# Middle stage feed-forward and linear layers regrouped into whole-stage phases, with a new score lead in attention

A Trainium2 kernel in raw Bass, reviewed for correctness before it was run.

## The reference

~~~python
import numpy as np
import jax
import jax.numpy as jnp
def _softmax(x, axis=-1):
    return jax.nn.softmax(x, axis=axis)
def _gelu(x):
    return jax.nn.gelu(x, approximate=True)
def _silu(x):
    return jax.nn.silu(x)
def _sigmoid(x):
    return jax.nn.sigmoid(x)
def _layernorm(x, axis=-1, eps=1e-05):
    m = jnp.mean(x, axis=axis, keepdims=True)
    v = jnp.var(x, axis=axis, keepdims=True)
    return (x - m) / jnp.sqrt(v + eps)
def _scatter_add(tgt, idx, src, axis=0):
    return tgt.at[idx].add(src)
def _segment_sum(src, seg, n):
    return jax.ops.segment_sum(src, seg, n)
kernel_name = 'mk_seq_postln_d2_jaxref_r8_32e182'
def setup_inputs(seed: int=0):
    np.random.seed(seed)
    _w = jnp.asarray
    def _L0_attn_setup():
        import jax, jax.numpy as jnp
        import numpy as np
        B, S, D, H = (2, 256, 128, 16)
        HD = D // H
        FF = 512
        NUM_ITERS = 8
        DT = 0.1
        LN_EPS = 1e-05
        def _ln(x, g, b):
            m = jnp.mean(x, axis=-1, keepdims=True)
            v = jnp.var(x, axis=-1, keepdims=True)
            return (x - m) * jax.lax.rsqrt(v + LN_EPS) * g + b
        def _forward(x, qkv_w, qkv_b, out_w, out_b, g_attn, b_attn, g1, b1, g2, b2, w_ctx, w_x, b_inl, ff_w1, ff_b1, ff_w2, ff_b2):
            b, s, d = x.shape
            xn = _ln(x, g_attn, b_attn)
            qkv = (xn @ qkv_w + qkv_b).reshape(b, s, 3, H, HD)
            qkv = jnp.transpose(qkv, (2, 0, 3, 1, 4))
            q, k, v = (qkv[0], qkv[1], qkv[2])
            scores = jnp.einsum('bhqd,bhkd->bhqk', q, k) / np.sqrt(HD).astype(np.float32)
            causal = jnp.triu(jnp.ones((s, s), dtype=bool), 1)
            scores = jnp.where(causal[None, None], -jnp.inf, scores)
            attn_w = jax.nn.softmax(scores, axis=-1)
            attn = jnp.einsum('bhqk,bhkd->bhqd', attn_w, v)
            attn = jnp.transpose(attn, (0, 2, 1, 3)).reshape(b, s, d)
            attn = attn @ out_w + out_b
            x = x + attn
            ctx = attn.reshape(b * s, d)
            xs = _ln(x, g1, b1).reshape(b * s, d)
            vs = jnp.zeros_like(xs)
            def step(carry, _):
                xs, vs = carry
                u = jnp.tanh(ctx @ w_ctx + xs @ w_x + b_inl)
                vn = vs + DT * (u - xs - vs)
                xn_ = xs + DT * vn
                return ((xn_, vn), None)
            (xs, vs), _ = jax.lax.scan(step, (xs, vs), None, length=NUM_ITERS)
            x = x + xs.reshape(b, s, d)
            h = _ln(x, g2, b2)
            h = jax.nn.gelu(h @ ff_w1 + ff_b1, approximate=False)
            x = x + (h @ ff_w2 + ff_b2)
            return x
        key = jax.random.key(seed)
        ks = jax.random.split(key, 16)
        def xav(k, shape):
            lim = np.sqrt(6.0 / (shape[0] + shape[1]))
            return jax.random.uniform(k, shape, minval=-lim, maxval=lim, dtype=jnp.float32)
        return {'x': jax.random.normal(ks[0], (B, S, D), dtype=jnp.float32), 'qkv_w': xav(ks[1], (D, 3 * D)), 'qkv_b': jnp.zeros((3 * D,), jnp.float32), 'out_w': xav(ks[2], (D, D)), 'out_b': jnp.zeros((D,), jnp.float32), 'g_attn': jnp.ones((D,), jnp.float32), 'b_attn': jnp.zeros((D,), jnp.float32), 'g1': jnp.ones((D,), jnp.float32), 'b1': jnp.zeros((D,), jnp.float32), 'g2': jnp.ones((D,), jnp.float32), 'b2': jnp.zeros((D,), jnp.float32), 'w_ctx': xav(ks[3], (D, D)), 'w_x': xav(ks[4], (D, D)), 'b_inl': jnp.zeros((D,), jnp.float32), 'ff_w1': xav(ks[5], (D, FF)), 'ff_b1': jnp.zeros((FF,), jnp.float32), 'ff_w2': xav(ks[6], (FF, D)), 'ff_b2': jnp.zeros((D,), jnp.float32)}
    _L0_attn_in = _L0_attn_setup()
    def _L0_ffn_setup():
        import jax, jax.numpy as jnp
        import numpy as np
        R = 64
        key = jax.random.key(seed)
        k1, k2, k3 = jax.random.split(key, 3)
        B, S, D_IN, D_OUT = (8, 512, 128, 128)
        x = jax.random.normal(k1, (B, S, D_IN), dtype=jnp.float32)
        weight = jax.random.normal(k2, (D_OUT, D_IN), dtype=jnp.float32) * (1.0 / np.sqrt(D_IN))
        disha = jax.random.normal(k3, (R, D_OUT), dtype=jnp.float32) * 0.01
        return {'x': x, 'weight': weight, 'disha': disha}
    _L0_ffn_in = _L0_ffn_setup()
    def _L1_attn_setup():
        import jax, jax.numpy as jnp
        import numpy as np
        B, S, E, H = (4, 256, 128, 16)
        HD = E // H
        key = jax.random.key(seed)
        ks = jax.random.split(key, 5)
        scale = 1.0 / np.sqrt(E)
        x = jax.random.normal(ks[0], (B, S, E), dtype=jnp.float32)
        Wqkv = jax.random.uniform(ks[1], (E, 3 * E), dtype=jnp.float32, minval=-scale, maxval=scale)
        bqkv = jax.random.uniform(ks[2], (3 * E,), dtype=jnp.float32, minval=-scale, maxval=scale)
        Wout = jax.random.uniform(ks[3], (E, E), dtype=jnp.float32, minval=-scale, maxval=scale)
        bout = jax.random.uniform(ks[4], (E,), dtype=jnp.float32, minval=-scale, maxval=scale)
        return {'x': x, 'Wqkv': Wqkv, 'bqkv': bqkv, 'Wout': Wout, 'bout': bout}
    _L1_attn_in = _L1_attn_setup()
    def _L1_ffn_setup():
        import jax, jax.numpy as jnp
        import numpy as np
        HIDDEN = 128
        INTER = 512
        key = jax.random.key(seed)
        k1, k2, k3, k4, k5 = jax.random.split(key, 5)
        hidden_states = jax.random.normal(k1, (4, 256, HIDDEN), dtype=jnp.float32)
        W1 = jax.random.normal(k2, (HIDDEN, INTER), dtype=jnp.float32) * (1.0 / np.sqrt(HIDDEN))
        b1 = jax.random.normal(k3, (INTER,), dtype=jnp.float32) * 0.02
        W2 = jax.random.normal(k4, (INTER, HIDDEN), dtype=jnp.float32) * (1.0 / np.sqrt(INTER))
        b2 = jax.random.normal(k5, (HIDDEN,), dtype=jnp.float32) * 0.02
        return {'hidden_states': hidden_states, 'W1': W1, 'b1': b1, 'W2': W2, 'b2': b2}
    _L1_ffn_in = _L1_ffn_setup()
    _d = {'L0_attn_x': _L0_attn_in['x'], 'L0_attn_qkv_w': _L0_attn_in['qkv_w'], 'L0_attn_qkv_b': _L0_attn_in['qkv_b'], 'L0_attn_out_w': _L0_attn_in['out_w'], 'L0_attn_out_b': _L0_attn_in['out_b'], 'L0_attn_g_attn': _L0_attn_in['g_attn'], 'L0_attn_b_attn': _L0_attn_in['b_attn'], 'L0_attn_g1': _L0_attn_in['g1'], 'L0_attn_b1': _L0_attn_in['b1'], 'L0_attn_g2': _L0_attn_in['g2'], 'L0_attn_b2': _L0_attn_in['b2'], 'L0_attn_w_ctx': _L0_attn_in['w_ctx'], 'L0_attn_w_x': _L0_attn_in['w_x'], 'L0_attn_b_inl': _L0_attn_in['b_inl'], 'L0_attn_ff_w1': _L0_attn_in['ff_w1'], 'L0_attn_ff_b1': _L0_attn_in['ff_b1'], 'L0_attn_ff_w2': _L0_attn_in['ff_w2'], 'L0_attn_ff_b2': _L0_attn_in['ff_b2'], 'L0_ffn_weight': _L0_ffn_in['weight'], 'L0_ffn_disha': _L0_ffn_in['disha'], 'L1_attn_Wqkv': _L1_attn_in['Wqkv'], 'L1_attn_bqkv': _L1_attn_in['bqkv'], 'L1_attn_Wout': _L1_attn_in['Wout'], 'L1_attn_bout': _L1_attn_in['bout'], 'L1_ffn_W1': _L1_ffn_in['W1'], 'L1_ffn_b1': _L1_ffn_in['b1'], 'L1_ffn_W2': _L1_ffn_in['W2'], 'L1_ffn_b2': _L1_ffn_in['b2']}
    _x0 = _d['L0_attn_x']
    _d['L0_attn_x'] = jax.random.normal(jax.random.fold_in(jax.random.key(seed), 1), (4, 1024, 128), dtype=_x0.dtype)
    del _x0
    return _d
def reference(L0_attn_x, L0_attn_qkv_w, L0_attn_qkv_b, L0_attn_out_w, L0_attn_out_b, L0_attn_g_attn, L0_attn_b_attn, L0_attn_g1, L0_attn_b1, L0_attn_g2, L0_attn_b2, L0_attn_w_ctx, L0_attn_w_x, L0_attn_b_inl, L0_attn_ff_w1, L0_attn_ff_b1, L0_attn_ff_w2, L0_attn_ff_b2, L0_ffn_weight, L0_ffn_disha, L1_attn_Wqkv, L1_attn_bqkv, L1_attn_Wout, L1_attn_bout, L1_ffn_W1, L1_ffn_b1, L1_ffn_W2, L1_ffn_b2):
    def _L0_attn_ref(x, qkv_w, qkv_b, out_w, out_b, g_attn, b_attn, g1, b1, g2, b2, w_ctx, w_x, b_inl, ff_w1, ff_b1, ff_w2, ff_b2):
        import jax, jax.numpy as jnp
        import numpy as np
        B, S, D, H = (2, 256, 128, 16)
        HD = D // H
        FF = 512
        NUM_ITERS = 8
        DT = 0.1
        LN_EPS = 1e-05
        def _ln(x, g, b):
            m = jnp.mean(x, axis=-1, keepdims=True)
            v = jnp.var(x, axis=-1, keepdims=True)
            return (x - m) * jax.lax.rsqrt(v + LN_EPS) * g + b
        def _forward(x, qkv_w, qkv_b, out_w, out_b, g_attn, b_attn, g1, b1, g2, b2, w_ctx, w_x, b_inl, ff_w1, ff_b1, ff_w2, ff_b2):
            b, s, d = x.shape
            xn = _ln(x, g_attn, b_attn)
            qkv = (xn @ qkv_w + qkv_b).reshape(b, s, 3, H, HD)
            qkv = jnp.transpose(qkv, (2, 0, 3, 1, 4))
            q, k, v = (qkv[0], qkv[1], qkv[2])
            scores = jnp.einsum('bhqd,bhkd->bhqk', q, k) / np.sqrt(HD).astype(np.float32)
            causal = jnp.triu(jnp.ones((s, s), dtype=bool), 1)
            scores = jnp.where(causal[None, None], -jnp.inf, scores)
            attn_w = jax.nn.softmax(scores, axis=-1)
            attn = jnp.einsum('bhqk,bhkd->bhqd', attn_w, v)
            attn = jnp.transpose(attn, (0, 2, 1, 3)).reshape(b, s, d)
            attn = attn @ out_w + out_b
            x = x + attn
            ctx = attn.reshape(b * s, d)
            xs = _ln(x, g1, b1).reshape(b * s, d)
            vs = jnp.zeros_like(xs)
            def step(carry, _):
                xs, vs = carry
                u = jnp.tanh(ctx @ w_ctx + xs @ w_x + b_inl)
                vn = vs + DT * (u - xs - vs)
                xn_ = xs + DT * vn
                return ((xn_, vn), None)
            (xs, vs), _ = jax.lax.scan(step, (xs, vs), None, length=NUM_ITERS)
            x = x + xs.reshape(b, s, d)
            h = _ln(x, g2, b2)
            h = jax.nn.gelu(h @ ff_w1 + ff_b1, approximate=False)
            x = x + (h @ ff_w2 + ff_b2)
            return x
        return _forward(x, qkv_w, qkv_b, out_w, out_b, g_attn, b_attn, g1, b1, g2, b2, w_ctx, w_x, b_inl, ff_w1, ff_b1, ff_w2, ff_b2)
    def _L0_ffn_ref(x, weight, disha):
        import jax, jax.numpy as jnp
        import numpy as np
        R = 64
        result = jnp.einsum('bsd,od->bso', x, weight)
        r = disha.shape[0]
        pooled = x.reshape(*x.shape[:-1], x.shape[-1] // r, r).sum(axis=-2)
        return result + pooled @ disha
    def _L1_attn_ref(x, Wqkv, bqkv, Wout, bout):
        import jax, jax.numpy as jnp
        import numpy as np
        B, S, E, H = (4, 256, 128, 16)
        HD = E // H
        b, s, e = x.shape
        qkv = x @ Wqkv + bqkv
        qkv = qkv.reshape(b, s, H, 3 * HD)
        q, k, v = (qkv[..., :HD], qkv[..., HD:2 * HD], qkv[..., 2 * HD:])
        scores = jnp.einsum('bqhd,bkhd->bhqk', q, k) / jnp.sqrt(jnp.float32(HD))
        attn = jax.nn.softmax(scores, axis=-1)
        out = jnp.einsum('bhqk,bkhd->bqhd', attn, v).reshape(b, s, e)
        return out @ Wout + bout
    def _L1_ffn_ref(hidden_states, W1, b1, W2, b2):
        import jax, jax.numpy as jnp
        import numpy as np
        HIDDEN = 128
        INTER = 512
        h = jax.nn.relu(jnp.einsum('bsh,hi->bsi', hidden_states, W1) + b1)
        return jnp.einsum('bsi,ih->bsh', h, W2) + b2
    x = L0_attn_x
    x = _layernorm(x + _L0_attn_ref(x, L0_attn_qkv_w, L0_attn_qkv_b, L0_attn_out_w, L0_attn_out_b, L0_attn_g_attn, L0_attn_b_attn, L0_attn_g1, L0_attn_b1, L0_attn_g2, L0_attn_b2, L0_attn_w_ctx, L0_attn_w_x, L0_attn_b_inl, L0_attn_ff_w1, L0_attn_ff_b1, L0_attn_ff_w2, L0_attn_ff_b2), axis=-1)
    x = _layernorm(x + _L0_ffn_ref(x, L0_ffn_weight, L0_ffn_disha), axis=-1)
    x = _layernorm(x + _L1_attn_ref(x, L1_attn_Wqkv, L1_attn_bqkv, L1_attn_Wout, L1_attn_bout), axis=-1)
    x = _layernorm(x + _L1_ffn_ref(x, L1_ffn_W1, L1_ffn_b1, L1_ffn_W2, L1_ffn_b2), axis=-1)
    return x
_drawn_inputs = setup_inputs
def setup_inputs(seed=0):
    import zlib
    import numpy as np
    out = dict(_drawn_inputs(seed))
    spreads = {'L0_attn_qkv_b': (0.0, 0.1),
     'L0_attn_out_b': (0.0, 0.1),
     'L0_attn_g_attn': (1.0, 0.6),
     'L0_attn_b_attn': (0.0, 0.1),
     'L0_attn_g1': (1.0, 0.2),
     'L0_attn_b1': (0.0, 0.271),
     'L0_attn_g2': (1.0, 0.2),
     'L0_attn_b2': (0.0, 0.416),
     'L0_attn_b_inl': (0.0, 0.8),
     'L0_attn_ff_b1': (0.0, 0.296),
     'L0_attn_ff_b2': (0.0, 0.268)}
    factors = {'L0_attn_w_ctx': 4.26, 'L1_ffn_b1': 4.999, 'L1_ffn_b2': 3.447}
    for name, (base, spread) in spreads.items():
        noise = np.random.default_rng([zlib.crc32(name.encode()), seed]).standard_normal(out[name].shape)
        drawn = base * np.exp(spread * noise) if base else spread * noise
        out[name] = jnp.asarray(drawn.astype(out[name].dtype))
    for name, factor in factors.items():
        out[name] = (out[name] * factor).astype(out[name].dtype)
    return out
~~~

## The kernel before

This version passed the check below.

Parts that the change does not touch are left out, as marked.

~~~python
import concourse.bass as bass
from concourse import mybir
from contextlib import ExitStack
F32 = mybir.dt.float32
BF16 = mybir.dt.bfloat16
ALU = mybir.AluOpType
ACT = mybir.ActivationFunctionType
AX_X = mybir.AxisListType.X
P = 128
B, SEQ, D = 4, 1024, 128
H, HD = 16, 8
FF = 512
ITERS = 8
DT = 0.1
EPS = 1e-5
TOK = B * SEQ
TILES = TOK // P
BANK = 512
CH = 512
CT = CH // P
NCH = 4
NLOOP = TOK // (CH * NCH)
QPART = (0, 0, 0, 1, 1, 2)
KPART = (0, 1, 2, 0, 1, 0)
NPROD = len(QPART)
PARTS = 3
MROW = 96
GH = 4
NG = H // GH
QT = SEQ // P
QH = SEQ // CH
SCALE = 1.0 / float(HD) ** 0.5
BF16_ONES = 1.0 + 0x3F80 / 2 ** 23
FREE = 1
# ... lines 35 to 42 left out
LOADS = 16 * (len(part_runs(QPART)) + len(part_runs(KPART)))
W_AT = {}
# ... lines 45 to 49 left out
W_COLS = _at
C_AT = {n: i for i, n in enumerate(
    ("bq0", "bk0", "bo0", "g_attn", "b_attn", "g1", "b1", "g2", "b2", "b_inl", "f0", "f1", "f2", "f3",
     "bq1", "bk1", "h0", "h1", "h2", "h3"))}
R_AT = {n: i for i, n in enumerate(("bv0", "fb2", "bv1", "bo1", "hb2"))}
def chunk_tiles(it, c):
    return bass.ds((it * NCH + c) * CT, CT)
def attention_steps(causal):
    return [(qh, kt, max(0, kt * P - qh * CH) if causal else 0) for qh in range(QH) for kt in range(QT)
            if not causal or kt * P < (qh + 1) * CH]
def score_units(causal):
    out = []
    for h in range(GH):
# ... lines 63 to 69 left out
def stage_semaphores(nc, ctx, prefix, taken):
    def sem(n):
        taken.append(ctx.enter_context(nc.semaphore(f"{prefix}_{n}")))
# ... lines 73 to 86 left out
def attention(nc, taken, name, causal, scr, scr_m, slots, loaded, written, v_tm, attn_tm, ident, mask_neg, ident_bf):
    steps = attention_steps(causal)
    units = score_units(causal)
    NS, NU = len(steps), len(units)
    first_of = [min(n for n, s in enumerate(steps) if s[0] == qh) for qh in range(QH)]
    last_of = [max(n for n, s in enumerate(steps) if s[0] == qh) for qh in range(QH)]
    heads_of = [[tuple(range(h, h + BANK // (CH - lo))) for h in range(0, GH, BANK // (CH - lo))]
                for _, _, lo in steps]
    exp_before = [sum(len(x) for x in heads_of[:n]) for n in range(NS + 1)]
    NE = exp_before[NS]
    diagonal = [causal and kt * P >= qh * CH for qh, kt, _ in steps]
    ND = sum(diagonal)
    PRING = 4
    SRING, ERING = 3, 3
    WEIGH = 4
    assert (NG * NS) % PRING == 0
    def since_last(k, units_of_group, ring):
        return ring if k >= ring else k + 1 + (units_of_group - 1 - k) % ring
    LEAD = NU // (3 if causal else 4) // 2 * 2
    WLAG = 2
    pieces = []
    for m in range(NG * NS + WLAG):
        pieces.append([])
        if m < NG * NS:
            pieces[m] += [("key", m, e) for e in range(len(heads_of[m % NS]))]
        if m >= WLAG:
            half = (len(pieces[m]) + 1) // 2
            pieces[m][half:half] = [("weigh", m - WLAG, h) for h in range(0, GH, WEIGH)]
    def piece_cost(kind, m, n):
        return (CH - steps[m % NS][2]) * (WEIGH if kind == "weigh" else len(heads_of[m % NS][n]))
    stream = [(1 + (LEAD + i) // NU, (LEAD + i) % NU) for i in range(NG * NU)]
    weight = [len(units[k][0]) * units[k][4] + 64 for _, k in stream]
    cost_sum = sum(piece_cost(*x) for ps in pieces[:NG * NS] for x in ps)
# ... lines 120 to 131 left out
    for m in range(NG * NS):
        for r, k in sum(units_after[m], []):
            if k == NU - 1:
                at = m + 1
                while through[at]:
# ... lines 137 to 146 left out
    TURNS = sum(len(t) for t in through)
    with ExitStack() as ctx:
        def sb(n, shape, dt):
            return ctx.enter_context(nc.sbuf_tensor(f"{name}_{n}", shape, dt))
# ... lines 151 to 161 left out
        ps = ctx.enter_context(nc.psum_tensor(f"{name}_ps", [P, 8 * BANK], F32))
        FIRST_RING = SRING + ERING
# ... lines 164 to 209 left out
        def _(pool):
# ... lines 211 to 214 left out
            def body(b, u, more):
                for n, (qh, kt, lo) in enumerate(steps):
# ... lines 217 to 219 left out
                    if diagonal[n]:
# ... lines 221 to 224 left out
                        pool.affine_select(out=blk, in_=blk, compare_op=ALU.is_ge, fill=0.0, base=0,
                                           pattern=[[0, GH], [1, P]], channel_multiplier=-1)\
                            .then_inc(masked, 1)
            pool.memset(held[:, :], 0.0).then_inc(masked, FREE)
            for i in range(2):
                pool.memset(vs[i][:, :, :, :], 0.0).then_inc(v_clear, 1)
# ... lines 231 to 241 left out
        def _(act):
            def evacuate(b, u, qh):
                act.wait_ge(weighed, count(NS, b, u, PRING + last_of[qh] + 1))
                act.wait_ge(turned, count(QH, b, u, FREE + qh))
                act.activation(outT[:, :], pv_ps, ACT.Copy).then_inc(evacuated, 1)
            with act.Fori(0, B) as b:
                due = {}
# ... lines 249 to 266 left out
        def _(dve):
            def reduce(b, r, k, bank):
# ... lines 269 to 271 left out
                src = ps[:, bank * BANK:bank * BANK + len(hs) * w].rearrange("p (h k) -> p h k", h=len(hs))
                dve.tensor_reduce(dst, src, AX_X, ALU.max, negate=True).then_inc(reduced, 1)
                if k == NU - 1:
                    join(b, r)
            def join(b, r):
                dve.wait_ge(reduced, count_units(b, r, NU))
                if not isinstance(b, int) or b or r:
                    dve.wait_ge(max_turned, count(1, b, r, 0))
                dve.tensor_tensor(negm[:, :], negp[r % 2][:, :, 0], negp[r % 2][:, :, 1], ALU.min)\
                    .then_inc(max_joined, 1)
            def split(b, r, turns):
                src = t_ps[0:GH * QT, 0:P]
                dve.wait_ge(max_turned, count(1, b, r, 1))
                if not isinstance(b, int) or b or r:
                    dve.wait_ge(max_stored, count(16, b, r, 0))
                dve.tensor_copy(msp[:, 0, :], src).then_inc(max_part, 1)
                dve.wait_ge(max_part, count(3, b, r, 1))
                dve.tensor_tensor(mres[:, 0, :], src, msp[:, 0, :], ALU.subtract).then_inc(turn_read, 1)
                dve.wait_ge(turn_read, turns + 1)
                dve.tensor_copy(msp[:, 1, :], mres[:, 0, :]).then_inc(max_part, 1)
                dve.wait_ge(max_part, count(3, b, r, 2))
                dve.tensor_tensor(mres[:, 1, :], mres[:, 0, :], msp[:, 1, :], ALU.subtract).then_inc(max_part, 1)
                dve.wait_ge(max_part, count(3, b, r, 3))
                dve.tensor_copy(msp[:, 2, :], mres[:, 1, :]).then_inc(max_split, 1)
            def norm(b, u, qh):
                src = t_ps.rearrange("p (t h c) -> p t h c", t=CT, h=GH)
                dve.wait_ge(turned, count(QH, b, u, FREE + qh + 1))
                dve.reciprocal(rc[:, :, :], src[:, :, :, HD]).then_inc(recips, 1)
                dve.wait_ge(recips, count(QH, b, u, qh + 1))
                dst = attn_tm[:, bass.ds(b * QT + qh * CT, CT), u * GH * HD:(u + 1) * GH * HD]
# ... lines 302 to 334 left out
        def _(pe):
# ... lines 336 to 378 left out
            def through_bank(b, what, turns):
                if not isinstance(turns, int) or turns:
                    pe.wait_ge(turn_read, turns)
                if what[0] == "max":
                    pe.wait_ge(max_joined, count(1, b, what[1], 1))
                    pe.transpose(t_ps[0:GH * QT, 0:P], negm[:, :], ident).then_inc(max_turned, 1)
                    return
                pe.wait_ge(evacuated, count(QH, b, what[1], FREE + what[2] + 1))
# ... lines 387 to 389 left out
            def batch(b, last):
                units_at, turns_at = batch_schedule(last)
                turns = 1
                for m in range(NG * NS + WLAG + 1):
                    if m < NG * NS and m % NS == 0:
                        pe.wait_ge(max_rows[m // NS], 16 * (b + 1))
                    for i, (kind, step, n) in enumerate(pieces[m] if m < len(pieces) else ()):
                        if kind == "key":
                            key_scores(b, step, n)
                        else:
                            weigh(b, step, range(n, n + WEIGH))
                        for r, k in units_at[m][i]:
                            if k == 0:
                                pe.wait_ge(loaded[r % NG], LOADS * (b + r // NG + 1))
                            score(b, r, k, k % SRING, since_last(k, NU, SRING))
                    for what in turns_at[m]:
                        through_bank(b, what, TURNS * b + turns)
                        turns = turns + 1
            pe.wait_ge(loaded[0], LOADS)
            for k in range(NU):
                score(0, 0, k, k % FIRST_RING, FIRST_RING)
            pe.wait_ge(loaded[1], LOADS)
            for k in range(LEAD):
                score(0, 1, k, k % SRING, since_last(k, NU, SRING))
                if k == 3:
                    through_bank(0, ("max", 0), 0)
            pe.wait_ge(reduced, NU)
            with pe.Fori(0, B - 1) as b:
                batch(b, False)
            batch(B - 1, True)
class Norm:
    def __init__(self, ctx, nc, taken, name, roots):
        def sb(n, shape):
            return ctx.enter_context(nc.sbuf_tensor(f"{name}_{n}", shape, F32))
        sem = stage_semaphores(nc, ctx, name, taken)
        self.eps, self.neg_half = roots
        self.bst, self.mv = sb("bst", [P, NCH, CT, 6]), sb("mv", [P, NCH, CT, 2])
        self.ve, self.rs = sb("ve", [P, NCH, CT]), sb("rs", [P, NCH, CT])
        self.held = sb("held", [P, 2])
        self.stats_in, self.mean_var, self.eps_added, self.rooted, self.done = (
            sem(n) for n in ("stats_in", "mean_var", "eps_added", "rooted", "done"))
    def on_vector(self, dve, n0, before, src, dst):
        def stats(c):
            for t in range(CT):
                last = dve.bn_stats(self.bst[:, c, t, :], src(c)[:, t, :])
            last.then_inc(self.stats_in, 1)
        def mean(c):
            for t in range(CT):
                last = dve.bn_aggr(self.mv[:, c, t, :], self.bst[:, c, t, :])
            last.then_inc(self.mean_var, 1)
        def scale(c):
            dve.wait_ge(self.rooted, n0 + c + 1)
            for t in range(CT):
                last = dve.tensor_scalar(dst(c)[:, t, :], src(c)[:, t, :], self.mv[:, c, t, 0:1],
                                         self.rs[:, c, t:t + 1], ALU.subtract, ALU.mult)
            last.then_inc(self.done, 1)
        for c in range(NCH):
            if c >= 2:
                dve.wait_ge(self.stats_in, n0 + c - 1)
            before(c)
            stats(c)
            if c >= 2:
                mean(c - 2)
        for c in range(NCH):
            if c < 2:
                dve.wait_ge(self.stats_in, n0 + NCH - 1 + c)
            scale(c)
            if c < 2:
                mean(NCH - 2 + c)
    def one_chunk(self, dve, n, c, before, src, dst):
        before(c)
        for t in range(CT):
            last = dve.bn_stats(self.bst[:, c, t, :], src(c)[:, t, :])
        last.then_inc(self.stats_in, 1)
        dve.wait_ge(self.stats_in, n + 1)
        dve.tensor_copy(self.held[:, 1:2], self.held[:, 0:1])
        for t in range(CT):
            last = dve.bn_aggr(self.mv[:, c, t, :], self.bst[:, c, t, :])
        last.then_inc(self.mean_var, 1)
        dve.wait_ge(self.rooted, n + 1)
        for t in range(CT):
            last = dve.tensor_scalar(dst(c)[:, t, :], src(c)[:, t, :], self.mv[:, c, t, 0:1],
                                     self.rs[:, c, t:t + 1], ALU.subtract, ALU.mult)
        last.then_inc(self.done, 1)
    def root(self, pool, n, c):
        pool.wait_ge(self.mean_var, n + 1)
        pool.tensor_tensor(self.ve[:, c, :], self.mv[:, c, :, 1], self.eps[:, 0:CT], ALU.add)\
            .then_inc(self.eps_added, 1)
        pool.wait_ge(self.eps_added, n + 1)
        pool.tensor_tensor(self.rs[:, c, :], self.ve[:, c, :], self.neg_half[:, 0:CT], ALU.pow)\
            .then_inc(self.rooted, 1)
def turn(pe, bank, src, ident):
    for t in range(CT):
        last = pe.transpose(bank[:, t * P:(t + 1) * P], src[:, t * P:(t + 1) * P], ident)
    return last
def tokens_out(pe, bank, src, weight):
    for t in range(CT):
        last = pe.matmul(bank[:, t * P:(t + 1) * P], src[:, t * P:(t + 1) * P], weight, start=True, stop=True)
    return last
class Qkv:
    def __init__(self, ctx, nc, taken, name, wq, wk, wv, bq, bk, bv, scr, slots, loaded, written, v_tm, x32, part):
# ... lines 491 to 500 left out
        self.v_mm, self.v_ev = sem("v_mm"), sem("v_ev")
    def pe(self, pe, it, ready, src, bank):
        for s in range(2):
            for c in range(NCH):
# ... lines 505 to 511 left out
        for c in range(NCH):
            pe.wait_ge(self.ev[0], FREE + NCH * it + c + 1)
            tokens_out(pe, bank[4 + c], src[:, c, :], self.wv).then_inc(self.v_mm, 1)
    def act(self, act, it, bank):
        for s in range(2):
# ... lines 517 to 533 left out
    def rest(self, eng, s, it):
# ... lines 535 to 538 left out
        for c in range(NCH):
            eng.wait_ge(self.second[s], NCH * it + c + 1)
            eng.tensor_tensor(self.part[s][:, c, 2, :], self.x32[s][:, c, :], self.part[s][:, c, 1, :],
                              ALU.subtract).then_inc(self.parted[s], 1)
    def values(self, dve, it, bank):
        for c in range(NCH):
            dve.wait_ge(self.v_mm, NCH * it + c + 1)
            dve.tensor_tensor(self.v_tm[:, chunk_tiles(it, c), :], bank[4 + c].rearrange("p (t f) -> p t f", f=P),
                              self.bv.unsqueeze(1).to_broadcast([P, CT, P]), ALU.add).then_inc(self.v_ev, 1)
    def write(self, sp, it):
        for c in range(NCH):
# ... lines 550 to 554 left out
    def on_sync(self, sp):
# ... lines 556 to 563 left out
        self.write(sp, NLOOP - 1)
def rows(t):
    return t.rearrange("p (t f) -> p t f", f=P)
def banks(ps):
    return [ps[:, n * BANK:(n + 1) * BANK] for n in range(8)]
def first_stage(nc, taken, W, C, R, scr, slots, loaded, written, x_in, x_tm, v_tm, ident, roots):
    with ExitStack() as ctx:
        def sb(n, shape=(P, NCH, CH), dt=F32):
            return ctx.enter_context(nc.sbuf_tensor(f"a_{n}", list(shape), dt))
# ... lines 573 to 575 left out
        bank = banks(ctx.enter_context(nc.psum_tensor("a_ps", [P, 8 * BANK], F32)))
# ... lines 577 to 602 left out
        def _(dve):
            dve.sem_inc(qkv.v_ev, FREE)
            dve.sem_inc(qkv.parted[0], FREE)
            with dve.Fori(0, NLOOP) as it:
                def before(c):
                    dve.wait_ge(x_in[c * CH // SEQ], 16 * (it + 1))
                ln.on_vector(dve, NCH * it, before, lambda c: x_tm[:, chunk_tiles(it, c), :],
# ... lines 610 to 613 left out
        def _(pe):
            with pe.Fori(0, NLOOP) as it:
                for c in range(NCH):
                    pe.wait_ge(ln.done, NCH * it + c + 1)
                    pe.wait_ge(qkv.ev[1], FREE + NCH * it)
                    turn(pe, bank[c], n_tm[:, c, :], ident).then_inc(n_turned, 1)
                qkv.pe(pe, it, x_ready, xT, bank)
def middle_stage(nc, taken, W, C, R, scr, slots, loaded, written, x_tm, v_tm, attn_tm, ident, roots,
                 wx_step, w_lin):
    with ExitStack() as ctx:
        def sb(n, shape=(P, NCH, CH), dt=F32):
            return ctx.enter_context(nc.sbuf_tensor(f"m_{n}", list(shape), dt))
        sem = stage_semaphores(nc, ctx, "m", taken)
        pool3 = ctx.enter_context(nc.sbuf_tensor("m_n_x2_xx", [P, 3, NCH, CH], F32))
# ... lines 628 to 633 left out
        both = ctx.enter_context(nc.sbuf_tensor("m_u_t", [P, 2, NCH, CH], F32))
# ... lines 635 to 641 left out
        bank = banks(ctx.enter_context(nc.psum_tensor("m_ps", [P, 8 * BANK], F32)))
# ... lines 643 to 656 left out
        def _(pool):
            pool.sem_inc(qkv.parted[1], FREE)
            with pool.Fori(0, NLOOP) as it:
                n0 = NCH * it
                for c in range(NCH):
                    ln1.root(pool, n0 + c, c)
                for c in range(NCH):
                    for i in range(NCH):
                        if c == 0:
                            pool.wait_ge(written[i], FREE + 2 * 16 * it)
                    pool.tensor_tensor(rows(xx[:, c, :]), x_tm[:, chunk_tiles(it, c), :],
                                       R("fb2").unsqueeze(1).to_broadcast([P, CT, P]), ALU.add)\
                        .then_inc(xb_ready, 1)
                for k in range(ITERS):
                    for c in range(NCH):
                        m = (ITERS * it + k) * NCH + c
                        pool.wait_ge(tanhed, m + 1)
                        if k:
                            pool.wait_ge(moved, m - NCH + 1)
                        pool.tensor_tensor((t if k else w)[:, c, :], u[:, c, :], xs[:, c, :], ALU.subtract)\
                            .then_inc(lagged, 1)
                for c in range(NCH):
                    pool.wait_ge(x2_ready, n0 + c + 1)
                    pool.wait_ge(xb_ready, n0 + c + 1)
                    pool.tensor_tensor(xx[:, c, :], xx[:, c, :], x2[:, c, :], ALU.add).then_inc(xx_ready, 1)
                for c in range(NCH):
                    ln2.root(pool, n0 + c, c)
                for c in range(NCH + 1):
                    if c < NCH:
                        ln3.root(pool, n0 + c, c)
                    if c >= 1:
                        ln4.root(pool, n0 + c - 1, c - 1)
                qkv.rest(pool, 1, it)
        @block.scalar
        def _(act):
            act.sem_inc(qkv.ev[0], FREE)
            act.sem_inc(qkv.ev[1], FREE)
            with act.Fori(0, NLOOP) as it:
                n0 = NCH * it
                for c in range(NCH):
                    act.wait_ge(qkv.parted[0], FREE + n0)
                    act.activation(rows(at[:, c, :]), attn_tm[:, chunk_tiles(it, c), :], ACT.Copy)\
                        .then_inc(at_ready, 1)
                for c in range(NCH):
                    act.wait_ge(at_turned, n0 + c + 1)
                    act.wait_ge(qkv.parted[1], FREE + n0)
                    act.activation(aT[:, c, :], bank[c], ACT.Copy).then_inc(aT_ready, 1)
                for c in range(NCH):
                    act.wait_ge(c_mm, n0 + c + 1)
                    act.activation(cT[:, c, :], bank[4 + c], ACT.Identity, bias=C("bo0")).then_inc(cT_ready, 1)
                for c in range(NCH):
                    act.wait_ge(n1_turned, n0 + c + 1)
                    act.activation(xs[:, c, :], bank[4 + c], ACT.Identity, bias=C("b1"), scale=C("g1"))\
                        .then_inc(xs_ready, 1)
                for k in range(ITERS):
                    for c in range(NCH):
                        m = (ITERS * it + k) * NCH + c
                        act.wait_ge(z_ready, m + 1)
                        act.activation(u[:, c, :], bank[c], ACT.Tanh, bias=C("b_inl")).then_inc(tanhed, 1)
                for c in range(NCH):
                    act.wait_ge(n2_turned, n0 + c + 1)
                    act.activation(hT[:, c, :], bank[c], ACT.Identity, bias=C("b2"), scale=C("g2"))\
                        .then_inc(hT_ready, 1)
                for c in range(NCH + 3):
                    for j in range(4 if c < NCH else 0):
                        act.wait_ge(f_mm, 4 * (n0 + c) + j + 1)
                        if c >= 2:
                            act.wait_ge(o_mm, n0 + c - 1)
                        act.activation(hh[c % 2][:, j, :], bank[4 + j], ACT.Gelu, bias=C(f"f{j}"))\
                            .then_inc(gelued, 1)
                    if 0 <= c - 2 < NCH:
                        act.wait_ge(y1_turned, n0 + c - 2 + 1)
                        act.activation(hT[:, c - 2, :], bank[c - 2], ACT.Copy).then_inc(y1T_ready, 1)
                    if c - 3 >= 0:
                        act.wait_ge(y2_turned, n0 + c - 3 + 1)
                        act.activation(hT[:, c - 3, :], bank[c - 3], ACT.Copy).then_inc(y2T_ready, 1)
                        act.activation(x_tm[:, chunk_tiles(it, c - 3), :], rows(y2[:, c - 3, :]), ACT.Copy)\
                            .then_inc(y2_kept, 1)
                act.wait_ge(ln4.done, n0 + NCH)
                qkv.act(act, it, bank)
        @block.vector
        def _(dve):
            def norm(ln, n0, before, src, dst):
                ln.on_vector(dve, n0, before, lambda c: rows(src[:, c, :]), lambda c: rows(dst[:, c, :]))
            dve.sem_inc(qkv.v_ev, FREE)
            dve.sem_inc(qkv.parted[0], FREE)
            dve.memset(ln3.held[:, :], 0.0)
            dve.memset(ln4.held[:, :], 0.0)
            with dve.Fori(0, NLOOP) as it:
                n0 = NCH * it
                def before_ln1(c):
                    dve.wait_ge(c_turned, n0 + c + 1)
                    dve.tensor_tensor(rows(x1[:, c, :]), rows(bank[c]), x_tm[:, chunk_tiles(it, c), :], ALU.add)\
                        .then_inc(x1_ready, 1)
                    dve.wait_ge(x1_ready, n0 + c + 1)
                for c in range(NCH):
                    dve.wait_ge(written[c], FREE + 2 * 16 * it)
                norm(ln1, n0, before_ln1, x1, n_tm)
                for k in range(ITERS):
                    for c in range(NCH):
                        m = (ITERS * it + k) * NCH + c
                        dve.wait_ge(lagged, m + 1)
                        if k:
                            dve.scalar_tensor_tensor(out=w[:, c, :], in0=w[:, c, :], scalar=1.0 - DT, in1=t[:, c, :],
                                                     op0=ALU.mult, op1=ALU.add).then_inc(sped, 1)
                            dve.wait_ge(sped, ((ITERS - 1) * it + k - 1) * NCH + c + 1)
                        dve.scalar_tensor_tensor(out=xs[:, c, :], in0=w[:, c, :], scalar=DT * DT, in1=xs[:, c, :],
                                                 op0=ALU.mult, op1=ALU.add).then_inc(moved, 1)
                def before_ln2(c):
                    dve.wait_ge(xs_turned, n0 + c + 1)
                    dve.tensor_tensor(x2[:, c, :], bank[4 + c], x1[:, c, :], ALU.add).then_inc(x2_ready, 1)
                    dve.wait_ge(x2_ready, n0 + c + 1)
                norm(ln2, n0, before_ln2, x2, n_tm)
                def before_ln3(c):
                    dve.wait_ge(o_mm, n0 + c + 1)
                    dve.wait_ge(xx_ready, n0 + c + 1)
                    dve.tensor_tensor(x3[:, c, :], bank[c], xx[:, c, :], ALU.add).then_inc(x3_ready, 1)
                    dve.wait_ge(x3_ready, n0 + c + 1)
                def before_ln4(c):
                    dve.wait_ge(lin_mm, n0 + c + 1)
                    dve.tensor_tensor(y2p[:, c, :], bank[c], y1[:, c, :], ALU.add).then_inc(y2p_ready, 1)
                    dve.wait_ge(y2p_ready, n0 + c + 1)
                for c in range(NCH + 1):
                    if c < NCH:
                        ln3.one_chunk(dve, n0 + c, c, before_ln3, lambda i: rows(x3[:, i, :]),
                                      lambda i: rows(y1[:, i, :]))
                    if c >= 1:
                        ln4.one_chunk(dve, n0 + c - 1, c - 1, before_ln4, lambda i: rows(y2p[:, i, :]),
                                      lambda i: rows(y2[:, i, :]))
                qkv.values(dve, it, bank)
                qkv.rest(dve, 0, it)
        @block.tensor
        def _(pe):
            with pe.Fori(0, NLOOP) as it:
                n0 = NCH * it
                for c in range(NCH):
                    pe.wait_ge(at_ready, n0 + c + 1)
                    pe.wait_ge(qkv.ev[1], FREE + n0)
                    turn(pe, bank[c], at[:, c, :], ident).then_inc(at_turned, 1)
                for c in range(NCH):
                    pe.wait_ge(aT_ready, n0 + c + 1)
                    pe.wait_ge(qkv.v_ev, FREE + n0)
                    pe.matmul(bank[4 + c], W("o0"), aT[:, c, :], start=True, stop=True).then_inc(c_mm, 1)
                for c in range(NCH):
                    pe.wait_ge(cT_ready, n0 + c + 1)
                    turn(pe, bank[c], cT[:, c, :], ident).then_inc(c_turned, 1)
                for c in range(NCH):
                    pe.wait_ge(ln1.done, n0 + c + 1)
                    turn(pe, bank[4 + c], n_tm[:, c, :], ident).then_inc(n1_turned, 1)
                for c in range(NCH):
                    pe.wait_ge(xs_ready, n0 + c + 1)
                    pe.matmul(bank[c], W("ctx"), cT[:, c, :], start=True, stop=False)
                    pe.matmul(bank[c], W("x"), xs[:, c, :], start=False, stop=True).then_inc(z_ready, 1)
                for k in range(ITERS - 1):
                    for c in range(NCH):
                        if k:
                            pe.wait_ge(sped, ((ITERS - 1) * it + k - 1) * NCH + c + 1)
                        else:
                            pe.wait_ge(lagged, ITERS * n0 + c + 1)
                        pe.matmul(bank[c], wx_step, w[:, c, :], start=False, stop=True, skip_group_check=True)\
                            .then_inc(z_ready, 1)
                for c in range(NCH):
                    pe.wait_ge(moved, (ITERS * it + ITERS - 1) * NCH + c + 1)
                    turn(pe, bank[4 + c], xs[:, c, :], ident).then_inc(xs_turned, 1)
                for c in range(NCH):
                    pe.wait_ge(ln2.done, n0 + c + 1)
                    turn(pe, bank[c], n_tm[:, c, :], ident).then_inc(n2_turned, 1)
                def down(c):
                    pe.wait_ge(gelued, 4 * (n0 + c) + 4)
                    for i in range(CT):
                        for j in range(4):
                            last = pe.matmul(bank[c][:, i * P:(i + 1) * P], hh[c % 2][:, j, i * P:(i + 1) * P],
                                             W("f2")[:, j * P:(j + 1) * P], start=j == 0, stop=j == 3)
                    last.then_inc(o_mm, 1)
                pe.wait_ge(x2_ready, n0 + NCH)
                for c in range(NCH + 3):
                    if c < NCH:
                        pe.wait_ge(hT_ready, n0 + c + 1)
                        for j in range(4):
                            if c:
                                pe.wait_ge(gelued, 4 * (n0 + c - 1) + j + 1)
                            pe.matmul(bank[4 + j], W("f1")[:, j * P:(j + 1) * P], hT[:, c, :], start=True, stop=True)\
                                .then_inc(f_mm, 1)
                    if 0 <= c - 2 < NCH:
                        pe.wait_ge(ln3.done, n0 + c - 2 + 1)
                        turn(pe, bank[c - 2], y1[:, c - 2, :], ident).then_inc(y1_turned, 1)
                    if c - 3 >= 0:
                        pe.wait_ge(ln4.done, n0 + c - 3 + 1)
                        turn(pe, bank[c - 3], y2[:, c - 3, :], ident).then_inc(y2_turned, 1)
                    if 0 <= c - 1 < NCH:
                        down(c - 1)
                    if 0 <= c - 2 < NCH:
                        pe.wait_ge(y1T_ready, n0 + c - 2 + 1)
                        tokens_out(pe, bank[c - 2], hT[:, c - 2, :], w_lin).then_inc(lin_mm, 1)
                qkv.pe(pe, it, y2T_ready, hT, bank)
def last_stage(nc, taken, W, C, R, out, x_tm, attn_tm, ident, roots):
    with ExitStack() as ctx:
        def sb(n, shape=(P, NCH, CH), dt=F32):
            return ctx.enter_context(nc.sbuf_tensor(f"e_{n}", list(shape), dt))
        sem = stage_semaphores(nc, ctx, "e", taken)
        xb, x1, y3, yb, hT, x4, y4 = (sb(n) for n in "xb x1 y3 yb hT x4 y4".split())
        at, aT = hh = sb("at_hh0"), sb("aT_hh1")
        bank = banks(ctx.enter_context(nc.psum_tensor("e_ps", [P, 8 * BANK], F32)))
        ln5, ln6 = (Norm(ctx, nc, taken, f"e_ln{i}", roots) for i in (5, 6))
        (at_ready, at_turned, aT_ready, o_mm, xb_ready, x1_ready, yb_ready, y3_turned, hT_ready, f_mm, relued, d_mm,
         x4_ready) = (sem(n) for n in ("at_ready at_turned aT_ready o_mm xb_ready x1_ready yb_ready y3_turned "
                                       "hT_ready f_mm relued d_mm x4_ready").split())
        stored = [sem(f"stored{c}") for c in range(NCH)]
        block = ctx.enter_context(nc.Block())
        @block.sync
        def _(sp):
            for c in range(NCH):
                sp.sem_inc(stored[c], FREE)
            with sp.Fori(0, NLOOP) as it:
                for c in range(NCH):
                    sp.wait_ge(ln6.done, NCH * it + c + 1)
                    sp.dma_start(out.rearrange("b (n p) d -> p (b n) d", p=P)[:, chunk_tiles(it, c), :],
                                 rows(y4[:, c, :])).then_inc(stored[c], 16)
            for c in range(NCH):
                sp.wait_ge(stored[c], FREE + 16 * NLOOP)
        @block.gpsimd
        def _(pool):
            with pool.Fori(0, NLOOP) as it:
                n0 = NCH * it
                for c in range(NCH):
                    pool.tensor_tensor(rows(xb[:, c, :]), x_tm[:, chunk_tiles(it, c), :],
                                       R("bo1").unsqueeze(1).to_broadcast([P, CT, P]), ALU.add)\
                        .then_inc(xb_ready, 1)
                for c in range(NCH):
                    ln5.root(pool, n0 + c, c)
                for c in range(NCH):
                    pool.wait_ge(ln5.done, n0 + c + 1)
                    pool.tensor_tensor(rows(yb[:, c, :]), rows(y3[:, c, :]),
                                       R("hb2").unsqueeze(1).to_broadcast([P, CT, P]), ALU.add)\
# ... lines 891 to 894 left out
        def _(act):
            act.sem_inc(relued, FREE)
            with act.Fori(0, NLOOP) as it:
# ... lines 898 to 902 left out
                for c in range(NCH):
                    act.wait_ge(at_turned, n0 + c + 1)
                    act.activation(aT[:, c, :], bank[c], ACT.Copy).then_inc(aT_ready, 1)
                for c in range(NCH):
                    act.wait_ge(y3_turned, n0 + c + 1)
                    act.activation(hT[:, c, :], bank[c], ACT.Copy).then_inc(hT_ready, 1)
                for c in range(NCH):
                    for j in range(4):
                        act.wait_ge(f_mm, 4 * (n0 + c) + j + 1)
                        if c >= 2:
                            act.wait_ge(d_mm, FREE + n0 + c - 1)
# ... lines 914 to 916 left out
        def _(dve):
            def norm(ln, n0, before, src, dst):
                ln.on_vector(dve, n0, before, lambda c: rows(src[:, c, :]), lambda c: rows(dst[:, c, :]))
            dve.sem_inc(x4_ready, FREE)
# ... lines 921 to 937 left out
        def _(pe):
            pe.sem_inc(d_mm, FREE)
            with pe.Fori(0, NLOOP) as it:
                n0 = NCH * it
                for c in range(NCH):
                    pe.wait_ge(at_ready, n0 + c + 1)
                    pe.wait_ge(x4_ready, FREE + n0)
                    turn(pe, bank[c], at[:, c, :], ident).then_inc(at_turned, 1)
                for c in range(NCH):
                    pe.wait_ge(aT_ready, n0 + c + 1)
                    pe.wait_ge(relued, FREE + 4 * n0)
                    tokens_out(pe, bank[4 + c], aT[:, c, :], W("o1")).then_inc(o_mm, 1)
                for c in range(NCH):
                    pe.wait_ge(ln5.done, n0 + c + 1)
                    turn(pe, bank[c], y3[:, c, :], ident).then_inc(y3_turned, 1)
                def down(c):
                    pe.wait_ge(relued, FREE + 4 * (n0 + c) + 4)
                    for i in range(CT):
# ... lines 956 to 960 left out
                for c in range(NCH):
                    pe.wait_ge(hT_ready, n0 + c + 1)
                    for j in range(4):
                        if c:
                            pe.wait_ge(relued, FREE + 4 * (n0 + c - 1) + j + 1)
                        pe.matmul(bank[4 + j], W("g1")[:, j * P:(j + 1) * P], hT[:, c, :], start=True, stop=True)\
                            .then_inc(f_mm, 1)
                    if c:
                        down(c - 1)
                down(NCH - 1)
def two_layer_kernel(nc, x, w_pack, c_pack, r_pack, out):
    scr = [nc.dram_tensor(f"scr_{n}", [PARTS * HD, H, TOK], BF16, kind="Internal").ap() for n in ("q0", "k0", "q1", "k1")]
    scr_m = [nc.dram_tensor(f"scr_m{i}", [3, B * H * QT, P], BF16, kind="Internal").ap() for i in range(2)]
    with ExitStack() as ctx:
        def sb(n, shape, dt=F32):
            return ctx.enter_context(nc.sbuf_tensor(n, shape, dt))
        def sem(n):
            return ctx.enter_context(nc.semaphore(n))
# ... lines 979 to 1005 left out
        W_FIRST = 3 * D
        with nc.Block() as block:
# ... lines 1008 to 1024 left out
            def _(pool):
                pool.memset(ident[:, :], 0.0).then_inc(blank, 1)
                pool.memset(mask_neg[:, :], 0.0).then_inc(blank, 1)
                pool.memset(roots[0][:, :], EPS)
# ... lines 1029 to 1058 left out
def kernel(**inputs):
# ... lines 1060 to 1089 left out
    for name, v in (("x", a["L0_attn_x"]), ("w_pack", w_pack), ("c_pack", c_pack), ("r_pack", r_pack)):
        v = np.ascontiguousarray(v)
        arrays[f"in_{name}"] = v
        args.append(nc.dram_tensor(f"in_{name}", v.shape, mb.dt.from_np(v.dtype), kind="ExternalInput").ap())
    args.append(nc.dram_tensor("out_0", (B, SEQ, D), mb.dt.float32, kind="ExternalOutput").ap())
# ... lines 1095 to 1098 left out
~~~

## The change

The change runs more score units of the next head group ahead of the key steps, setting `LEAD` to 9/20 of a group's units in the causal layer and 6/20 in the other. In the middle stage it replaces the chunk-by-chunk interleaving of the third and fourth layer norms with four-chunk phases: feed-forward, norm, linear layer, norm. Both norms go through `on_vector` like the others, so `one_chunk` and its `held` tile are removed. The transposes of `y1` and `y2` move to banks 4 to 7, while the linear layer's output stays in banks 0 to 3.

~~~diff
--- before.py
+++ after.py
@@ -101,9 +101,9 @@
     WEIGH = 4
     assert (NG * NS) % PRING == 0
     def since_last(k, units_of_group, ring):
         return ring if k >= ring else k + 1 + (units_of_group - 1 - k) % ring
-    LEAD = NU // (3 if causal else 4) // 2 * 2
+    LEAD = NU * (9 if causal else 6) // 20
     WLAG = 2
     pieces = []
     for m in range(NG * NS + WLAG):
         pieces.append([])
@@ -424,9 +424,8 @@
         sem = stage_semaphores(nc, ctx, name, taken)
         self.eps, self.neg_half = roots
         self.bst, self.mv = sb("bst", [P, NCH, CT, 6]), sb("mv", [P, NCH, CT, 2])
         self.ve, self.rs = sb("ve", [P, NCH, CT]), sb("rs", [P, NCH, CT])
-        self.held = sb("held", [P, 2])
         self.stats_in, self.mean_var, self.eps_added, self.rooted, self.done = (
             sem(n) for n in ("stats_in", "mean_var", "eps_added", "rooted", "done"))
     def on_vector(self, dve, n0, before, src, dst):
         def stats(c):
@@ -455,23 +454,8 @@
                 dve.wait_ge(self.stats_in, n0 + NCH - 1 + c)
             scale(c)
             if c < 2:
                 mean(NCH - 2 + c)
-    def one_chunk(self, dve, n, c, before, src, dst):
-        before(c)
-        for t in range(CT):
-            last = dve.bn_stats(self.bst[:, c, t, :], src(c)[:, t, :])
-        last.then_inc(self.stats_in, 1)
-        dve.wait_ge(self.stats_in, n + 1)
-        dve.tensor_copy(self.held[:, 1:2], self.held[:, 0:1])
-        for t in range(CT):
-            last = dve.bn_aggr(self.mv[:, c, t, :], self.bst[:, c, t, :])
-        last.then_inc(self.mean_var, 1)
-        dve.wait_ge(self.rooted, n + 1)
-        for t in range(CT):
-            last = dve.tensor_scalar(dst(c)[:, t, :], src(c)[:, t, :], self.mv[:, c, t, 0:1],
-                                     self.rs[:, c, t:t + 1], ALU.subtract, ALU.mult)
-        last.then_inc(self.done, 1)
     def root(self, pool, n, c):
         pool.wait_ge(self.mean_var, n + 1)
         pool.tensor_tensor(self.ve[:, c, :], self.mv[:, c, :, 1], self.eps[:, 0:CT], ALU.add)\
             .then_inc(self.eps_added, 1)
@@ -680,13 +664,12 @@
                     pool.wait_ge(xb_ready, n0 + c + 1)
                     pool.tensor_tensor(xx[:, c, :], xx[:, c, :], x2[:, c, :], ALU.add).then_inc(xx_ready, 1)
                 for c in range(NCH):
                     ln2.root(pool, n0 + c, c)
-                for c in range(NCH + 1):
-                    if c < NCH:
-                        ln3.root(pool, n0 + c, c)
-                    if c >= 1:
-                        ln4.root(pool, n0 + c - 1, c - 1)
+                for c in range(NCH):
+                    ln3.root(pool, n0 + c, c)
+                for c in range(NCH):
+                    ln4.root(pool, n0 + c, c)
                 qkv.rest(pool, 1, it)
         @block.scalar
         def _(act):
             act.sem_inc(qkv.ev[0], FREE)
@@ -716,33 +699,30 @@
                 for c in range(NCH):
                     act.wait_ge(n2_turned, n0 + c + 1)
                     act.activation(hT[:, c, :], bank[c], ACT.Identity, bias=C("b2"), scale=C("g2"))\
                         .then_inc(hT_ready, 1)
-                for c in range(NCH + 3):
-                    for j in range(4 if c < NCH else 0):
+                for c in range(NCH):
+                    for j in range(4):
                         act.wait_ge(f_mm, 4 * (n0 + c) + j + 1)
                         if c >= 2:
                             act.wait_ge(o_mm, n0 + c - 1)
                         act.activation(hh[c % 2][:, j, :], bank[4 + j], ACT.Gelu, bias=C(f"f{j}"))\
                             .then_inc(gelued, 1)
-                    if 0 <= c - 2 < NCH:
-                        act.wait_ge(y1_turned, n0 + c - 2 + 1)
-                        act.activation(hT[:, c - 2, :], bank[c - 2], ACT.Copy).then_inc(y1T_ready, 1)
-                    if c - 3 >= 0:
-                        act.wait_ge(y2_turned, n0 + c - 3 + 1)
-                        act.activation(hT[:, c - 3, :], bank[c - 3], ACT.Copy).then_inc(y2T_ready, 1)
-                        act.activation(x_tm[:, chunk_tiles(it, c - 3), :], rows(y2[:, c - 3, :]), ACT.Copy)\
-                            .then_inc(y2_kept, 1)
+                for c in range(NCH):
+                    act.wait_ge(y1_turned, n0 + c + 1)
+                    act.activation(hT[:, c, :], bank[4 + c], ACT.Copy).then_inc(y1T_ready, 1)
+                for c in range(NCH):
+                    act.wait_ge(y2_turned, n0 + c + 1)
+                    act.activation(hT[:, c, :], bank[4 + c], ACT.Copy).then_inc(y2T_ready, 1)
+                    act.activation(x_tm[:, chunk_tiles(it, c), :], rows(y2[:, c, :]), ACT.Copy).then_inc(y2_kept, 1)
                 act.wait_ge(ln4.done, n0 + NCH)
                 qkv.act(act, it, bank)
         @block.vector
         def _(dve):
             def norm(ln, n0, before, src, dst):
                 ln.on_vector(dve, n0, before, lambda c: rows(src[:, c, :]), lambda c: rows(dst[:, c, :]))
             dve.sem_inc(qkv.v_ev, FREE)
             dve.sem_inc(qkv.parted[0], FREE)
-            dve.memset(ln3.held[:, :], 0.0)
-            dve.memset(ln4.held[:, :], 0.0)
             with dve.Fori(0, NLOOP) as it:
                 n0 = NCH * it
                 def before_ln1(c):
                     dve.wait_ge(c_turned, n0 + c + 1)
@@ -771,19 +751,14 @@
                     dve.wait_ge(o_mm, n0 + c + 1)
                     dve.wait_ge(xx_ready, n0 + c + 1)
                     dve.tensor_tensor(x3[:, c, :], bank[c], xx[:, c, :], ALU.add).then_inc(x3_ready, 1)
                     dve.wait_ge(x3_ready, n0 + c + 1)
+                norm(ln3, n0, before_ln3, x3, y1)
                 def before_ln4(c):
                     dve.wait_ge(lin_mm, n0 + c + 1)
                     dve.tensor_tensor(y2p[:, c, :], bank[c], y1[:, c, :], ALU.add).then_inc(y2p_ready, 1)
                     dve.wait_ge(y2p_ready, n0 + c + 1)
-                for c in range(NCH + 1):
-                    if c < NCH:
-                        ln3.one_chunk(dve, n0 + c, c, before_ln3, lambda i: rows(x3[:, i, :]),
-                                      lambda i: rows(y1[:, i, :]))
-                    if c >= 1:
-                        ln4.one_chunk(dve, n0 + c - 1, c - 1, before_ln4, lambda i: rows(y2p[:, i, :]),
-                                      lambda i: rows(y2[:, i, :]))
+                norm(ln4, n0, before_ln4, y2p, y2)
                 qkv.values(dve, it, bank)
                 qkv.rest(dve, 0, it)
         @block.tensor
         def _(pe):
@@ -828,27 +803,27 @@
                             last = pe.matmul(bank[c][:, i * P:(i + 1) * P], hh[c % 2][:, j, i * P:(i + 1) * P],
                                              W("f2")[:, j * P:(j + 1) * P], start=j == 0, stop=j == 3)
                     last.then_inc(o_mm, 1)
                 pe.wait_ge(x2_ready, n0 + NCH)
-                for c in range(NCH + 3):
-                    if c < NCH:
-                        pe.wait_ge(hT_ready, n0 + c + 1)
-                        for j in range(4):
-                            if c:
-                                pe.wait_ge(gelued, 4 * (n0 + c - 1) + j + 1)
-                            pe.matmul(bank[4 + j], W("f1")[:, j * P:(j + 1) * P], hT[:, c, :], start=True, stop=True)\
-                                .then_inc(f_mm, 1)
-                    if 0 <= c - 2 < NCH:
-                        pe.wait_ge(ln3.done, n0 + c - 2 + 1)
-                        turn(pe, bank[c - 2], y1[:, c - 2, :], ident).then_inc(y1_turned, 1)
-                    if c - 3 >= 0:
-                        pe.wait_ge(ln4.done, n0 + c - 3 + 1)
-                        turn(pe, bank[c - 3], y2[:, c - 3, :], ident).then_inc(y2_turned, 1)
-                    if 0 <= c - 1 < NCH:
+                for c in range(NCH):
+                    pe.wait_ge(hT_ready, n0 + c + 1)
+                    for j in range(4):
+                        if c:
+                            pe.wait_ge(gelued, 4 * (n0 + c - 1) + j + 1)
+                        pe.matmul(bank[4 + j], W("f1")[:, j * P:(j + 1) * P], hT[:, c, :], start=True, stop=True)\
+                            .then_inc(f_mm, 1)
+                    if c:
                         down(c - 1)
-                    if 0 <= c - 2 < NCH:
-                        pe.wait_ge(y1T_ready, n0 + c - 2 + 1)
-                        tokens_out(pe, bank[c - 2], hT[:, c - 2, :], w_lin).then_inc(lin_mm, 1)
+                down(NCH - 1)
+                for c in range(NCH):
+                    pe.wait_ge(ln3.done, n0 + c + 1)
+                    turn(pe, bank[4 + c], y1[:, c, :], ident).then_inc(y1_turned, 1)
+                for c in range(NCH):
+                    pe.wait_ge(y1T_ready, n0 + c + 1)
+                    tokens_out(pe, bank[c], hT[:, c, :], w_lin).then_inc(lin_mm, 1)
+                for c in range(NCH):
+                    pe.wait_ge(ln4.done, n0 + c + 1)
+                    turn(pe, bank[4 + c], y2[:, c, :], ident).then_inc(y2_turned, 1)
                 qkv.pe(pe, it, y2T_ready, hT, bank)
 def last_stage(nc, taken, W, C, R, out, x_tm, attn_tm, ident, roots):
     with ExitStack() as ctx:
         def sb(n, shape=(P, NCH, CH), dt=F32):
~~~

## The check

The check is the build for the chip, then a run in the instruction-level simulator with its race detector on. The run must end, and the outputs must be finite and agree with the reference within bounds. The ways it can end:

A. it passes
B. a data race: two accesses to the same memory (SBUF, PSUM or DRAM) that nothing orders, a PSUM bank conflict among them
C. a semaphore race: a wait that different increments can meet, or an increment or clear that is not ordered with a wait and can change what the wait sees
D. deadlock or hang: instructions wait on each other for ever, whether the build finds the cycle, the simulator stops, or the run times out
E. NaN or inf turns up in an output or on the way
F. wrong values: finite, but they differ from the reference by more than the check allows
G. a read of memory that was never written or still holds another tile's data, or an access out of bounds
H. the build refuses the kernel: no space, an operand or instruction that the hardware rules do not allow, or a check of the builder such as low-precision accumulation
I. the chip stops the program with an error

## The review, before the run

**Banks 4–7, middle stage (highest risk).** From the xs turn on, the uses in order are xs turn, f1, y1 turn, y2 turn, then Q and V.
- xs turn to f1: PE waits `x2_ready, n0 + NCH`, so the vector reads are over.
- f1 chunk to chunk: the wait on `gelued, 4 * (n0 + c - 1) + j + 1` covers reuse of each bank.
- f1 to y1 turn: `down(NCH - 1)` waits for `gelued` at 4(n0+3)+4, so all sixteen Gelu reads are done.
- y1 turn to y2 turn: before each `tokens_out`, PE waits `y1T_ready, n0 + c + 1`, so ACT has emptied bank 4+c.
- y2 turn to Q: `qkv.pe` gets `y2T_ready`, which ACT raises on the copy out of bank 4+c. The body is partly hidden. Its V matmul waits on `ev[0]`, and the first stage guards bank c with `ev[1]`, so Q uses 4+c and K uses c. A per-chunk wait on `ready` is needed for `src` in any case.

**Banks 0–3.** From the n2 turn on, the uses are n2 turn, `down`, lin, then K.
- `hT_ready` for chunk c+1, or chunk 3 for the last, is waited before `down(c)`.
- lin overwrites bank c after `ln3.done`, which follows the vector read in `before_ln3`.
- K follows `ln4.done`, hence the read in `before_ln4`.
- Each start/stop group in `down` closes before the next one starts in its bank. The Trainium skill's PSUM page says a start clears flags over the whole bank, so this order matters, and it holds.

**hT.** The y1T copy waits `y1_turned`, which PE issues after every f1 matmul. The y2T copy waits `y2_turned`, issued after every lin matmul. Both are safe.

**hh.** Gelu for c=2 waits `o_mm, n0 + 1`, and c=3 waits n0+2. PE runs f1(0), f1(1), down(0), f1(2), down(1), f1(3), down(2), down(3), so there is no cycle.

**Vector and Pool order.** `on_vector` puts `mean(0)` and `mean(1)` in the first loop, `mean(2)` after `scale(0)` and `mean(3)` after `scale(1)`. Pool roots ln3 0..3 and then ln4 0..3, which matches. Each norm gives 4 `stats_in`, `mean_var`, `rooted` and `done` per trip, as `n0 = NCH * it` expects. PE first waits on `ln3.done` after `down(3)`, so the vector engine can get all four `o_mm`.

**Same-engine reads.** The Trainium skill's VectorE page says program order does not protect a read after a write. `x3_ready`, `y2p_ready`, `stats_in` and `rooted` are all waited. `before_ln4` reads `y1` behind `lin_mm`, which descends from `ln3.done`.

**Aliased buffers.** Allocations are unchanged and partly hidden. The new order finishes ln3 before ln4 writes anything, so a chunk-aligned alias safe under interleaving stays safe. `act.wait_ge(ln4.done, n0 + NCH)` still precedes `qkv.act`.

**Removed names.** The visible uses of `held` and `one_chunk` on `Norm` go too. The `held` in attention is another tensor. The visible last stage defines `norm` through `on_vector`.

**LEAD (least trusted, since the scheduling lines are hidden).** Causal units appear to be 38 per group, so LEAD goes from 12 to 17. The other layer appears to have 64, so it goes from 16 to 19. Odd values are new.
- The bank is `k % SRING` within a group and does not depend on LEAD. For NU=38, k=0, `since_last` gives 2, which is unit 36, also in bank 0.
- The first group's ring of six leaves a wait that is exact or stricter.
- `stream` still covers NG*NU units, ending with the next batch's group 1 lead.
- Group r's last unit moves from about 68% to 55% of group r−1's steps (75% to 70% in the other layer). It stays inside the same group, so slot reloads and max rows keep their order.
- The prologue needs LEAD above 4, and 17 and 19 satisfy that.
- A hidden parity assumption would be the way to fail, but `SRING = 3` and one increment per reduce argue against it.

**Numerics.** The arithmetic is the same and only the schedule moves.

A 90%, B 3%, C 1%, D 3%, E 0.5%, F 1%, G 0.5%, H 1%, I 0%.
Forecast: A

## The result

The version passed the check.

## Which parts matter

Each of these was run through the same check:

- the change without its part at lines 428 to 473 (from `self.held = sb("held", [P, 2])`) of the kernel before: passed the check
- the change without its part at lines 727 to 734 (from `if 0 <= c - 2 < NCH:`) of the kernel before: deadlocked ("DeadlockException: Deadlock detected! / simulate(): machine quiescent with 53 timeline(s) still parked — deadlock: /   core 0 I-6438: parked on SemWait { wait: SyncWait { sync_type: semaphore, id: 195, ant_name: Some("m_qkv_q_parted"), wait_mode: sem_ge_imm, wait_value: Some(2), wait_reg: None }, receive_overhead_ns: 0 }")

## Why

The change turns an interleaved pipeline into four phases, so PE, ACT, the vector engine and Pool have to move to the new order together. The full version passed.

**The phase order between PE and ACT.** In the first trip, n0 = 0.
- PE runs f1(0), f1(1), down(0), f1(2), down(1), f1(3), down(2), down(3). Only then does it issue the first `turn(pe, bank[4 + c], y1[:, c, :], ident).then_inc(y1_turned, 1)`.
- `down(3)` waits `pe.wait_ge(gelued, 4 * (n0 + c) + 4)`, which is 16.
- ACT must therefore finish all sixteen Gelus before its first wait on `y1_turned`. The new ACT code does this, because the y1T copies stand in their own loop after the Gelu loop.

**The partial run shows this place matters.** Leaving out the ACT part at lines 727 to 734 keeps the old copies inside the Gelu loop.
- At c = 2, ACT finishes Gelu(2) and parks on `act.wait_ge(y1_turned, n0 + c - 2 + 1)`, value 1. Gelu(3) stands after that wait.
- PE stands in `down(3)`, needs 16 Gelus and finds 12. Its first y1 turn stands after `down(3)`. ACT and PE wait for each other.
- The vector engine has three `o_mm` and waits for the fourth in `before_ln3`. It never reaches `qkv.rest(dve, 0, it)`, which stands later.
- The timeline in the message waits for `m_qkv_q_parted` to reach 2. Its name and value fit the first increment of that `rest`, so it is a consequence of the cycle. The waiting line is among those left out.

**The vector engine against PE.** `on_vector` calls `before(c)` for all four chunks before any `scale`, so the first `ln3.done` needs four `o_mm`. PE first waits on `ln3.done` after `down(NCH - 1)`. With the old PE loop, that wait stood before `down(1)`. Combining that loop with `on_vector` would also close a cycle (not run).

**Pool.** `mean(2)` stands after `scale(0)` and `mean(3)` after `scale(1)`. Pool's two separate loops over `ln3.root` and `ln4.root` follow this order. Four increments per trip keep `n0 = NCH * it` exact over both trips.

**Banks 4 to 7.** f1 writes them and Gelu reads them, and the wait for 16 closes that use before the y1 turn. The y2 turn reuses bank 4+c after PE has waited `y1T_ready, n0 + c + 1`, so ACT has emptied it. ACT now reads `bank[4 + c]`, where PE writes. Reading `bank[c]` there would fetch other data (not run).

**Banks 0 to 3.** `tokens_out` overwrites bank c after `y1T_ready`. That follows `ln3.done`, and so the vector read in `before_ln3`.

**hT.** The y1T copy follows every f1 matmul, and the y2T copy follows every lin matmul, because PE issues `y1_turned` and `y2_turned` after them.

**The removed helper.** The change without the removal of `held` and `one_chunk` also passed. That part is cleanup.

**Not settled.** No run isolates `LEAD`. The value of `NU` and part of the lines that turn the lead into a schedule are left out. Both runs that passed had the new lead, and they are what speaks for it. The Q and K bank order inside `qkv.pe` is left out too.

## On a chip

The skill's ScalarE pages describe Gelu and Tanh results from the chip's tables as piecewise cubics that are not fp32-exact. The simulator pass does not show whether the new phases are faster on the chip, and nothing shown measures that.

## The review in hindsight

The forecast was right. The deciding step was "f1 to y1 turn: `down(NCH - 1)` waits for `gelued` at 4(n0+3)+4, so all sixteen Gelu reads are done", together with the PE order written out under **hh** and the remark that PE first waits on `ln3.done` after `down(3)`.

One gap is real. The count of sixteen was used for bank reuse, and the opposite duty was not stated: ACT may not wait on `y1_turned` before its last Gelu. The partial run that deadlocked broke exactly that. The visible ACT loops meet it, so the conclusion stands.

The `LEAD` paragraph gave numbers for `NU` and percentages of steps that rest on left-out lines. It marked the unit counts as apparent and named the place least trusted, which is fair. The percentages were stated more firmly than the visible code allows.

## What to carry to other kernels

When an interleaved pipeline becomes phases, write the new order of each engine side by side and check that no engine waits on a later phase before it has supplied everything the earlier phase needs. Changing one engine's loop and leaving another's in the old order can deadlock even though each wait looks sensible alone. In a deadlock report, the printed timeline may be far downstream, so trace back to the engine whose missing increment stands behind its own wait.
